# A change to a kernel

A Trainium2 kernel in raw Bass. Each change is traced through the code before it is run; then its result is given, and at the end why.

## The inputs

From the reference program:

~~~python
kernel_name = 'mk_early_fusion_d1_tok_img768_r4_0e612b'
~~~

The reference program's inputs, by name, type and shape:

~~~text
x: float32 [32, 3, 224, 224]
txt: float32 [32, 77, 192]
L0_tok_W: float32 [192, 3, 16, 16]
L0_tok_b: float32 [192]
L0_attn_dw_w: float32 [192, 1, 9]
L0_attn_pw_w: float32 [12, 16, 16]
L0_attn_pw_b: float32 [192]
L0_attn_ak_w: float32 [12, 9, 16]
L0_attn_ak_b: float32 [108]
L0_attn_pt_w: float32 [192, 192]
L0_attn_pt_b: float32 [192]
L0_ffn_Wg: float32 [192, 8]
L0_ffn_W1: float32 [8, 192, 1024]
L0_ffn_W2: float32 [8, 512, 192]
~~~

## The kernel

This version passes the check below. Parts that the changes do not touch are left out, as marked.

~~~python
import numpy as np
import concourse.bass as bass
from concourse import mybir
from contextlib import ExitStack
B, CIN, IMG, PATCH = 32, 3, 224, 16
GRID = IMG // PATCH
CURVE = 16
TI, TT, D = CURVE * CURVE, 77, 192
L = TI + TT
KC = CIN * PATCH * PATCH // 128
H, IPG, K = 12, 16, 9
PAD = (K - 1) // 2
D2 = D - 128
HA = 128 // IPG
HB = H - HA
E, TOPK, HID = 8, 2, 512
# ... lines 17 to 25 left out
BODY, HALF = 8, 3
UNITS = max(2 * k + min((E - k) * -(-TOPK * CAP // CHUNK), (TOPK * N + (E - k) * (CHUNK - 1)) // CHUNK) for k in range(E))
NHALF = UNITS % 2 + E
# ... lines 29 to 34 left out
CT = [128, 128, TT]
ROW = 2 * D + H * K
SEG, R = 32, 11
LROWS = SEG * R + 2 * PAD
GIMG = 128 // SEG
NG = B // GIMG
FULL, RL = L // R, L % R
SLICES = [(0, 6), (6, R)]
NSL = len(SLICES)
WIDE = max(b - a for a, b in SLICES)
PAIRS = [min(2 * n, R - 2) for n in range(-(-R // 2))]
AFTER = sum(r + 2 <= SLICES[0][1] for r in PAIRS)
BIG = 1e30
# ... lines 48 to 53 stand in the diff
def build(nc, x, txt, wpatch, tokb, dw, pw, pwb, akA, akB, akb, ptA, ptB, ptb, wg, wgpair, W1, W2,
          ident, lower, revrank, valid, slotbase, tokid, tiling, out):
    fp32, fp16, i32, u16 = mybir.dt.float32, mybir.dt.float16, mybir.dt.int32, mybir.dt.uint16
    ALU, ACT, AX = mybir.AluOpType, mybir.ActivationFunctionType, mybir.AxisListType
    rows = nc.dram_tensor("token_rows", (B, LROWS, ROW), fp32, kind="Internal").ap()
    xslots = nc.dram_tensor("expert_inputs", (NS + TS, XW), u16, kind="Internal").ap()
    begun = nc.dram_tensor("adds_begun", (2, BODY), i32, kind="Internal").ap()
    def wait(eng, sem, value):
        if isinstance(value, int) and value <= 0:
            return
        eng.wait_ge(sem, value)
    def settled(eng):
        eng.sem_inc(passed, 1)
    top = ExitStack()
    with top:
# ... lines 69 to 72 left out
        sb, _, sem = allocator(top)
# ... lines 74 to 93 left out
        def split_high(act, e, raw):
            if e >= EARLY:
                act.wait_ge(w_low, e - 1)
            nc.scalar.mul(w_all[:, e, 0, :], raw, WSCALE).then_inc(w_high, 1)
        def split_low(dve, e, raw, pieces=1):
            dve.wait_ge(w_high, e + 1)
            for lo in range(0, WROW, WROW // pieces):
                part = slice(lo, lo + WROW // pieces)
                ins = nc.vector.scalar_tensor_tensor(w_all[:, e, 1, part], raw[:, part], WSCALE, w_all[:, e, 0, part],
                                                     ALU.mult, ALU.subtract)
            ins.then_inc(w_low, 1)
        slab_end = slab[0] + E * 2 * WROW * 2
        def in_slab(name, shape):
            size = 4 * int(np.prod(shape[1:]))
            at = slab[0]
            slab[0] += -(-size // 32) * 32
            assert slab[0] <= slab_end
            return nc.alloc_sbuf_tensor_at(name, shape, fp32, offset=at)
# ... lines 112 to 117 left out
        with st:
            sb, pb, sem = allocator(st)
            idn = sb("identity", [128, 128])
            xb = [in_slab(f"patches{u}", [128, 2, KC * TI]) for u in range(2)]
            wp_sb = in_slab("wp_sb", [128, KC, D])
            tokb_sb = sb("tokb_sb", [128, 2 * D])
            dw_sb = sb("dw_sb", [128, 2, K])
            pw_sb = in_slab("pw_sb", [128, 2, 128])
# ... lines 126 to 139 stand in the diff
            rs = sb("rstd", [128, 2, 6])
            tmp6 = sb("tmp6", [128, 2, 6])
            cst = sb("pool_constants", [128, 4, R])
            vx = [sb(f"window_values{b}", [128, (R + 2 * PAD) * D]) for b in range(2)]
            kb = [sb(f"kb{b}", [128, R * H, K]) for b in range(2)]
            hg = [sb(f"hidden_group{b}", [128, R, D]) for b in range(2)]
            xn = sb("group_normed", [128, R, D])
            akb_sb = sb("akb_sb", [128, H * K])
            kmax = sb("kmax", [128, R * H])
            ksum = sb("ksum", [128, R * H])
# ... lines 150 to 155 stand in the diff
            stats2 = sb("stats2", [128, R, 6])
            mv2 = sb("mean_var2", [128, R, 2])
            rs2 = sb("rstd2", [128, 2, R])
# ... lines 159 to 164 left out
            NB = NBODY * BODY
# ... lines 166 to 179 left out
            bankT = [pb(f"bankT{c}") for c in range(2)]
            bankK = [pb(f"bankK{c}") for c in range(2)]
            bankL = [bankK[0], bankK[1], bankH[0]]
            prodL = [w_all[:, 2, u, 0:2 * SLICES[0][1] * D].bitcast(fp32) for u in range(2)]
            bankV = pb("bankV")
            bankN = pb("bankN")
            LG, CN = 256, 448
# ... lines 187 to 194 left out
            row_stored = [sem(f"row_stored{u}") for u in range(2)]
            conv_w_ready = sem("conv_w_ready")
# ... lines 197 to 200 left out
            ln_step, ln2_step = sem("ln_step"), sem("ln2_step")
            cst_set = sem("cst_set")
# ... lines 203 to 208 stand in the diff
            v_evac = sem("v_evac")
            kern_ready = sem("kern_ready")
# ... lines 211 to 225 left out
            idx_ready, scattered, rows_sent = sem("idx_ready"), sem("scattered"), sem("rows_sent")
            h_stored = [sem(f"h_stored{s}") for s in range(NSL)]
# ... lines 228 to 234 stand in the diff
            NCONST = 16 * (len(CONSTS) - NFIRST)
            FILLS = 3
            NFILL = 2 * FILLS
            NQ = len(PAIRS)
            NLN = 4
            LCOLS = [min(512, SLICES[0][1] * D - b * 512) for b in range(len(bankL))]
            STORES = [GIMG + int(lo < RL) for lo, _ in SLICES]
# ... lines 242 to 245 left out
            def last(p):
                return p == NPAIR - 1
            @block.sync
            def _(sp):
# ... lines 250 to 252 left out
                def load_txt(p):
                    u = p % 2
                    wait(sp, row_stored[u], 64 * (p // 2))
                    sp.dma_start(rowb[u][0:TT, 2, :, D:2 * D], txt[2 * p:2 * p + 2, :, :].rearrange("b t d -> t b d"))\
                      .then_inc(txt_loaded[u], 16)
                def store(p):
                    u = p % 2
                    sp.wait_ge(v_evac, 3 * p + 3)
                    sp.wait_ge(kern_evac, 3 * p + 3)
                    for m in range(2):
                        img = rows[2 * p + m:2 * p + m + 1, :, :]
                        sp.dma_start(img[:, PAD:PAD + TI, :].rearrange("b (c p) f -> p (b c) f", p=128),
                                     rowb[u][:, 0:2, m, :]).then_inc(row_stored[u], 16)
                        sp.dma_start(img[:, PAD + TI:PAD + L, :].rearrange("b p f -> p (b f)"),
                                     rowb[u][0:TT, 2, m, :]).then_inc(row_stored[u], 16)
                def load_window(g, u):
                    b = g % 2
                    sp.wait_ge(row_stored[u], 64 * (g + 1))
                    wait(sp, window_done, NSL * (g - 1))
                    for m in range(2 * u, 2 * u + 2):
                        seg = rows[g * GIMG + m:g * GIMG + m + 1, :, :]
                        ps = slice(m * SEG, (m + 1) * SEG)
                        body = seg[:, PAD:PAD + SEG * R, :].rearrange("b (s r) f -> (b s) r f", r=R)
                        sp.dma_start(kb[b][ps, :, :].rearrange("p (r h) k -> p r (h k)", h=H),
                                     body[:, :, 2 * D:ROW]).then_inc(vk_loaded[b], 16)
# ... lines 278 to 293 left out
                def store_slice(g, s):
                    sp.wait_ge(window_done, NSL * g + s + 1)
                    lo, hi = SLICES[s]
# ... lines 297 to 301 left out
                    for m in range(GIMG):
                        sp.dma_start(dst[m:m + 1, 0:FULL * R, :].rearrange("m (s r) d -> (m s) r d", r=R)[:, lo:hi, :],
                                     own[m * SEG:m * SEG + FULL, lo:hi, :]).then_inc(h_stored[s], 16)
# ... lines 305 to 336 left out
                for u in range(2):
                    sp.wait_ge(row_stored[u], 64 * NPAIR // 2)
# ... lines 339 to 347 left out
            def _(pool):
# ... lines 349 to 357 left out
                def layer_norm(mean, var, tmp, res, n, done, at, back=2):
                    TTn = nc.gpsimd.tensor_tensor
                    TTn(tmp[:, 0, :], var, cst[:, 1, 0:n], ALU.add).then_inc(done, 1)
                    pool.wait_ge(done, at + 1)
                    TTn(res[:, 0, :], tmp[:, 0, :], cst[:, 0, 0:n], ALU.pow).then_inc(done, 1)
                    pool.wait_ge(done, at + 2)
                    TTn(tmp[:, 1, :], mean, res[:, 0, :], ALU.mult).then_inc(done, 1)
                    pool.wait_ge(done, at + 3)
                    TTn(res[:, 1, :], tmp[:, 1, :], cst[:, back, 0:n], ALU.mult).then_inc(done, 1)
                def pair_norm(p):
                    pool.wait_ge(var_done, p + 1)
                    wait(pool, qn_ready, p)
                    layer_norm(mean[:, :], var[:, :], tmp6, rs, 6, ln_step, NLN * p, back=3)
                def slice_norm(g, s):
                    ss, n = slice(*SLICES[s]), NSL * g + s
                    pool.wait_ge(aggr2_done, n + 1)
                    wait(pool, xn_ready, n + 1 - NSL)
# ... lines 375 to 382 left out
                def scatter(g, half):
# ... lines 384 to 391 left out
                    if half:
                        pool.wait_ge(scattered, 16 * NSC * (g + 1))
                        pool.sem_inc(rows_sent, 1)
# ... lines 395 to 427 left out
            def _(act):
# ... lines 429 to 445 left out
                def moments(p):
                    u = p % 2
                    act.wait_ge(h_in_rows, 2 * p + 2)
                    act.wait_ge(txt_loaded[u], 16 * (p // 2 + 1))
                    wait(act, ln_step, NLN * p)
                    wait(act, tq_ready, 3 * p - 3)
                    settled(act)
                    def spare(n):
                        return qn[u][:, n // 2, n % 2 * D:(n % 2 + 1) * D]
                    for n in range(6):
                        ins = nc.scalar.activation(spare(n), rowb[u][:, n // 2, n % 2, D:2 * D], ACT.Identity,
                                                   scale=-1 / (D * ROOT), accum_out=mean[:, n:n + 1])
                        if n == 5:
                            ins.then_inc(mean_done, 1)
                        yield
                    act.wait_ge(mean_done, p + 1)
                    for n in range(6):
                        ins = nc.scalar.activation(spare(n), rowb[u][:, n // 2, n % 2, D:2 * D], ACT.Square,
                                                   bias=mean[:, n:n + 1], scale=1 / ROOT, accum_out=var[:, n:n + 1])
                        if n == 5:
                            ins.then_inc(var_done, 1)
                        yield
                def all_of(steps):
                    for _ in steps:
                        pass
                def normalise(p):
                    u = p % 2
                    act.wait_ge(ln_step, NLN * (p + 1))
                    wait(act, tq_ready, 3 * p - 3)
                    for c in (0, 1, 2):
                        for m in range(2):
                            parts = [(0, 0, D)] if m == 0 else [(2 * 128, 0, 128), (D, 128, D2)]
                            for to, ch, n in parts:
                                ins = nc.scalar.activation(
                                    qn[u][:, c, to:to + n], rowb[u][:, c, m, D + ch:D + ch + n], ACT.Identity,
                                    bias=rs[:, 1, 2 * c + m:2 * c + m + 1], scale=rs[:, 0, 2 * c + m:2 * c + m + 1])
                    ins.then_inc(qn_ready, 1)
                def tiles_out(p):
                    u = p % 2
                    for t in range(3):
# ... lines 486 to 492 stand in the diff
                        act.wait_ge(kern_ready, 3 * p + c + 1)
# ... lines 494 to 503 stand in the diff
                    act.wait_ge(ln2_step, NLN * (n + 1))
                    wait(act, xl_ready, n + 1 - NSL)
                    wait(act, tr_ready, NQ * g)
                    for r in range(*SLICES[s]):
                        ins = nc.scalar.activation(xn[:, r, :], hg[g % 2][:, r, :], ACT.Identity,
                                                   bias=rs2[:, 1, r:r + 1], scale=rs2[:, 0, r:r + 1])
                    ins.then_inc(xn_ready, 1)
                def high_parts(g, s):
                    act.wait_ge(xn_ready, NSL * g + s + 1)
                    if s == 0:
                        wait(act, rows_sent, g - 1)
                    ss = slice(*SLICES[s])
                    nc.scalar.copy(xrow16[g % 2][:, ss, 0:D], xn[:, ss, :]).then_inc(xh_ready, 1)
                def routing_out(g, lo, hi, beside=()):
                    for n in range(lo, hi):
                        act.wait_ge(tr_ready, NQ * g + n + 1)
                        if n == 0:
                            wait(act, lg_ready, g)
                        if n > 1:
                            act.wait_ge(routed, (NQ - 1) * g + n - 1)
                        nc.scalar.copy(xTr[n % 2][:, :], bankT[n % 2][:, 0:384]).then_inc(tr_evac, 1)
                        for _ in range(4 if beside else 0):
                            next(beside, None)
# ... lines 527 to 531 left out
                    nc.scalar.activation(ex[:, :], gap[:, :], ACT.Exp).then_inc(ex_ready, 1)
                all_of(moments(0))
                normalise(0)
# ... lines 535 to 545 stand in the diff
                        fill(1)
                    if it:
                        exponentials(it - 1)
                    tiles_out(p + 1)
                    scores_out(p)
# ... lines 551 to 560 stand in the diff
                        fill(2)
                    if not last(p + 1):
                        tiles_out(p + 2)
# ... lines 564 to 571 left out
                routing_out(NG - 2, 0, 3)
                exponentials(NG - 1)
                routing_out(NG - 2, 3, NQ)
# ... lines 575 to 580 left out
                act.wait_ge(tap_summed, K)
                for b, n in enumerate(LCOLS):
                    ins = nc.scalar.copy(hg[(NG - 1) % 2][:, :, :].rearrange("p r d -> p (r d)")[:, b * 512:b * 512 + n],
                                         bankL[b][:, 0:n])
                ins.then_inc(sum_out, 1)
                split_high(act, 2, raw_at(4))
                normalise_slice(NG - 1, 0)
                routing_out(NG - 1, 0, 2)
                high_parts(NG - 1, 0)
                routing_out(NG - 1, 2, AFTER)
                normalise_slice(NG - 1, 1)
                routing_out(NG - 1, AFTER, NQ)
# ... lines 593 to 595 left out
                    split_high(act, e, raw_at(e + 2))
            @block.vector
            def _(dve):
# ... lines 599 to 608 stand in the diff
                V.memset(base[:, :], 0.0)
                V.memset(zeros, 0.0).then_inc(zeroed, 1)
                def patches_out(p):
                    u = p % 2
                    wait(dve, row_stored[u], 64 * (p // 2))
                    for c in range(2):
                        dve.wait_ge(h_ready, 2 * p + c + 1)
                        V.tensor_tensor(rowb[u][:, c, :, D:2 * D],
                                        bankH[c][:, 0:2 * D].rearrange("p (m d) -> p m d", m=2),
                                        tokb_sb[:, :].rearrange("p (m d) -> p m d", m=2), ALU.add)\
                            .then_inc(h_in_rows, 1)
                def attend(p, t):
                    u = p % 2
# ... lines 622 to 635 stand in the diff
                    counted[0] += 1
                    return counted[0]
                def after(k):
                    dve.wait_ge(step, k)
                def softmax_top(g):
                    own = kb[g % 2]
                    dve.wait_ge(vk_loaded[g % 2], loads(g, 3))
                    kbf = own[:, :, :].rearrange("p (r h) k -> p r (h k)", h=H)
                    a = done(V.tensor_tensor(kbf, kbf, akb_sb[:, :].unsqueeze(1).to_broadcast([128, R, H * K]), ALU.add))
# ... lines 645 to 647 left out
                    V.tensor_tensor(own[:, :, :], own[:, :, :], kmax[:, :].unsqueeze(2).to_broadcast([128, R * H, K]),
                                    ALU.subtract).then_inc(sc_ready, 1)
                def softmax_end(g):
# ... lines 651 to 656 left out
                    V.tensor_tensor(own[:, :, :], own[:, :, :], krec[:, :].unsqueeze(2).to_broadcast([128, R * H, K]),
                                    ALU.mult).then_inc(weights_done, 1)
                    dve.wait_ge(weights_done, g + 1)
                def tap(g, s, k, to):
                    lo, hi = SLICES[s]
# ... lines 662 to 665 left out
                def window(g, s):
                    lo, hi = SLICES[s]
                    acc = hg[g % 2][:, lo:hi, :].rearrange("p a d -> p (a d)")
                    made, added = {}, {}
                    def mult(k):
# ... lines 671 to 688 left out
                def slice_stats(g, s):
                    settled(dve)
                    for r in range(*SLICES[s]):
                        ins = V.bn_stats(stats2[:, r, :], hg[g % 2][:, r, :])
                        if r == SLICES[s][0]:
                            ins.then_inc(window_done, 1)
# ... lines 695 to 697 left out
                    for r in range(*SLICES[s]):
                        ins = V.bn_aggr(mv2[:, r, :], stats2[:, r, :])
                    ins.then_inc(aggr2_done, 1)
                def top_two(g):
# ... lines 702 to 704 left out
                    dve.sem_inc(lg_read, 1)
# ... lines 706 to 725 left out
                    V.tensor_tensor(gap[:, :], m12[:, 1, :], m12[:, 0, :], ALU.subtract).then_inc(gap_ready, 1)
# ... lines 727 to 733 left out
                def offsets(g):
# ... lines 735 to 738 left out
                    dve.sem_inc(pre_read, 1)
                def places(g):
# ... lines 741 to 775 left out
                    wait(dve, rows_sent, g - 1)
# ... lines 777 to 785 left out
                def tile_list():
# ... lines 787 to 793 left out
                    expert, first, row, part_ = (prod[0][:, n * NB:(n + 1) * NB] for n in range(4))
# ... lines 795 to 846 left out
                    d = done(V.tensor_scalar(part_, expert, float(E - 1), None, ALU.min))
# ... lines 848 to 850 left out
                    grouped = part_.rearrange("p (i t) -> p i t", t=BODY)
                    d = done(V.tensor_tensor(grouped, grouped, places8.unsqueeze(1).to_broadcast([128, NBODY, BODY]), ALU.mult))
                    after(max(a, b, r))
                    a = done(V.tensor_tensor(half_row, half_row, half_numbers, ALU.add))
                    r = done(V.tensor_scalar(row, row, float(TS), float(NS), ALU.mult, ALU.min))
                    b = done(V.tensor_tensor(tile_first[:, :], first, unused, ALU.min))
                    after(max(a, d))
                    a = done(V.scalar_tensor_tensor(half_row, own[:, 0:1].to_broadcast([128, NHALF]), 2.0, half_row,
                                                    ALU.mult, ALU.add))
                    d = done(V.tensor_reduce(expert[:, 0:NBODY], grouped, AX.X, ALU.add))
                    after(max(a, r))
                    a = done(V.tensor_scalar(at_halves(row), half_row, float(CHUNK), float(NS), ALU.mult, ALU.min))
                    after(max(a, d))
                    a = done(V.tensor_copy(tile_row[:, :], row))
                    d = done(V.tensor_copy(tile_experts[:, :], expert[:, 0:NBODY]))
                    after(max(a, b, c, d))
# ... lines 867 to 876 stand in the diff
                        while weighted[0] <= g:
                            yield False
                        if g == 0:
                            dve.wait_ge(fill_done, 16 * NFILL)
                        for s in range(NSL):
                            for _ in window(g, s):
# ... lines 883 to 885 left out
                sums = windows()
                def part(n):
# ... lines 888 to 893 stand in the diff
                    if it:
                        patches_out(p + 1)
# ... lines 896 to 898 left out
                    if it > 1:
                        part(2)
                    attend(p, 1)
                    if it:
# ... lines 903 to 912 stand in the diff
                    if not last(p + 1):
                        patches_out(p + 2)
                    part(6)
                    attend(p + 1, 1)
                    part(8)
# ... lines 918 to 924 stand in the diff
                part(2 * NSL * K)
                softmax_top(g)
                softmax_end(g)
                own = window(g, 1)
                for k in range(K):
# ... lines 930 to 939 left out
                    if k >= 1:
                        next(own)
                        next(own)
# ... lines 943 to 956 left out
            def _(pe):
                T_ = nc.tensor
                def patch(p):
                    u = p % 2
                    pe.wait_ge(x_loaded[u], 16 * (p // 2 + 1))
                    for c in range(2):
                        wait(pe, h_in_rows, 2 * p + c - 1)
                        for m in range(2):
                            for kc in range(KC):
                                mm = T_.matmul(bankH[c][:, m * D:(m + 1) * D],
                                               xb[u][:, m, kc * TI + c * 128:kc * TI + c * 128 + 128],
                                               wp_sb[:, kc, :], start=(kc == 0), stop=(kc == KC - 1))
                        mm.then_inc(h_ready, 1)
                def transposes(p):
                    u = p % 2
                    pe.wait_ge(qn_ready, p + 1)
                    for t in range(3):
                        wait(pe, qT_done, 3 * p + t - 1)
                        for c in range(3):
                            T = CT[c]
                            mm = T_.transpose(bankT[(u + t) % 2][:, c * 128:c * 128 + T],
                                              qn[u][0:T, c, TILE_AT[t]:TILE_AT[t] + 128], idn[0:T, 0:T])
                        mm.then_inc(tq_ready, 1)
                def conv(p, t, beside=None, at=()):
# ... lines 981 to 1002 stand in the diff
                    wait(pe, kern_evac, 3 * p + c)
                    if c == 0 and p > 3:
                        if p % 2:
                            pe.wait_ge(lg_read, p // 2 - 1)
                        wait(pe, pre_read, p // 2 - 2)
                    T, n = CT[c], HA * K
                    for t in range(3):
                        mm = T_.matmul(bankN[0:T, t * n:(t + 1) * n], ca[u][:, t, 128 * c:128 * c + T],
                                       (akB_sb if t == 2 else akA_sb)[:, :], start=True, stop=True)
                    mm.then_inc(kern_ready, 1)
                def logits(g, p):
                    pe.wait_ge(qT_done, 3 * min(p + 1, NPAIR))
                    pe.wait_ge(kern_evac, 3 * p)
                    wait(pe, pre_read, g)
                    for n, r in enumerate(PAIRS):
                        have = sum(r + 1 >= hi for _, hi in SLICES) + 1
                        pe.wait_ge(xn_ready, NSL * g + have)
                        if n > 1:
                            pe.wait_ge(tr_evac, NQ * g + n - 1)
                        for i in range(3):
                            mm = T_.transpose(bankT[n % 2][:, i * 128:(i + 1) * 128],
                                              xn[:, r:r + 2, :].rearrange("p r d -> p (r d)")[:, i * 128:(i + 1) * 128],
                                              idn[:, :])
                        mm.then_inc(tr_ready, 1)
# ... lines 1027 to 1029 left out
                    route(g, NQ - 1).then_inc(lg_ready, 1)
                    yield
                def route(g, n):
                    r = PAIRS[n]
                    pe.wait_ge(tr_evac, NQ * g + n + 1)
# ... lines 1035 to 1037 left out
                    mm = T_.matmul(bankN[:, LG + r * E:LG + (r + 2) * E], xTr[n % 2][:, 128:256], wgP[:, :], start=False,
                                   stop=True)
                    if n < NQ - 1:
                        mm.then_inc(routed, 1)
                    return mm
                def counts_before(g):
                    pe.wait_ge(cnt_ready, g + 1)
                    pe.wait_ge(kern_evac, 3 * min(2 * g + 6, NPAIR))
                    T_.matmul(bankN[:, CN:CN + 16], low_sb[:, :], cnt[:, :], start=True, stop=True)
                    T_.matmul(bankN[:, CN + 16:CN + 32], ones[:, 0:128], cnt[:, :], start=True, stop=True)\
# ... lines 1048 to 1054 left out
                pe.wait_ge(conv_w_ready, 1)
                for it in range(NG):
                    p, h = 2 * it, it - 2
                    router = logits(h, p + 1) if it > 1 else None
                    for t in range(3):
                        conv(p, t)
# ... lines 1061 to 1063 left out
                    transposes(p + 1)
                    for c in range(3):
# ... lines 1066 to 1074 stand in the diff
                    if not last(p + 1):
                        transposes(p + 2)
                    for c in range(3):
# ... lines 1078 to 1081 left out
                for _ in logits(h, NPAIR):
# ... lines 1083 to 1087 left out
                for b, n in enumerate(LCOLS):
                    T_.matmul(bankL[b][:, 0:n], idn[:, :], hgf[:, b * 512:b * 512 + n], start=True, stop=False)
                for k in range(K):
                    pe.wait_ge(tap_made, k + 1)
                    for b, n in enumerate(LCOLS):
                        mm = T_.matmul(bankL[b][:, 0:n], idn[:, :], prodL[k % 2][:, b * 512:b * 512 + n],
                                       start=False, stop=(k == K - 1))
                    mm.then_inc(tap_summed, 1)
# ... lines 1096 to 1101 left out
        with st:
            sb, pb, sem = allocator(st)
            NX, NY, NMETA, SPARE = 4, 2, 4, 16
# ... lines 1105 to 1149 left out
            def _(sp):
                def body(i, tiles):
                    for t in range(tiles):
# ... lines 1153 to 1156 left out
                        wait(sp, up_ready, NJ * (n - NX + 1))
# ... lines 1158 to 1160 left out
                        sp.dma_start(xT[b][:, 0:3 * nch * CHUNK].rearrange("p (q s) -> p q s", q=3),
                                     tile[:, 0:META].bitcast(fp16), transpose=True).then_inc(xT_loaded[b], 16)
                        wait(sp, meta_done, n - NX + 1)
# ... lines 1164 to 1169 left out
            def _(pool):
# ... lines 1171 to 1195 left out
            def _(act):
                def body(i, tiles):
                    for t in range(tiles):
# ... lines 1199 to 1204 left out
                        def high(j):
                            act.wait_ge(prod_done, NJ * n + j + 1)
                            if j == 0:
                                wait(act, y_ready, n - 1)
                            nc.scalar.copy(hh[v][:, j, 0:s], hf[j % 2][:, 0:s]).then_inc(hi_done, 1)
                        for j in range(NJ):
                            act.wait_ge(gate_ready, NJ * n + j + 1)
                            wait(act, prod_done, NJ * n + j - 1)
# ... lines 1213 to 1219 left out
            def _(dve):
                V = nc.vector
                def evac_y(i, t):
                    n, v = BODY * i + t, t % 2
                    wait(dve, added[t % NY], adds(t % NY, i, t - NY + 1))
                    dve.wait_ge(y_ready, n + 1)
                    for c in range(chunks(i, t)):
                        last = V.tensor_scalar(yb[t % NY][:, c, :], bankY[v][:, c * D:(c + 1) * D],
                                               wsl[t % NMETA][:, c, :], None, ALU.mult)
                    last.then_inc(y_evac, 1)
                def body(i, tiles):
                    for t in range(tiles):
# ... lines 1232 to 1235 left out
                        wait(dve, added[before % NY], adds(before % NY, i, before + 1))
                        word = slot_meta[b][:, 0:nch, :].bitcast(fp32)
                        V.tensor_copy(meta[t % NMETA][:, 0:nch, :], slot_meta[b][:, 0:nch, :].bitcast(i32)[:, :, 0:1])
                        wait(dve, meta_done, n)
                        V.scalar_tensor_tensor(mine[:, 0:nch, :], word[:, :, 3:4], tile_rank[:, bass.ds(n, 1)], word[:, :, 2:3],
                                               ALU.is_equal, ALU.mult).then_inc(mine_done, 1)
# ... lines 1242 to 1245 left out
                        for j in range(NJ):
                            dve.wait_ge(silu_done, NJ * n + j + 1)
                            dve.wait_ge(up_ready, NJ * n + j + 1)
                            wait(dve, lo_done, NJ * n + j - 1)
# ... lines 1250 to 1265 left out
            def _(pe):
                T_ = nc.tensor
                def up(i, t, at):
# ... lines 1269 to 1275 left out
                    for j in range(NJ):
                        for half, o, ready in ((1, bankG[j % 2][:, 0:s], gate_ready), (0, bankU[j][:, 0:s], up_ready)):
                            if half:
                                wait(pe, silu_done, NJ * n + j - 1)
                            else:
                                wait(pe, prod_done, NJ * (n - 1) + j + 1)
                            lo = half * HID + j * 128
# ... lines 1283 to 1286 left out
                            T_.matmul(o, w(1, F1 + lo), both, start=False, stop=True).then_inc(ready, 1)
                def down(i, t, at):
# ... lines 1289 to 1292 left out
                    wait(pe, y_evac, n - 1)
                    for c in range(chunks(i, t)):
                        cs = slice(c * CHUNK, (c + 1) * CHUNK)
                        o = bankY[v][:, c * D:(c + 1) * D]
                        for j in range(NJ):
                            T_.matmul(o, hh[v][:, j, cs], w(0, j), start=(j == 0), stop=False)
                            T_.matmul(o, hh[v][:, j, cs], w(1, j), start=False, stop=False)
                            mm = T_.matmul(o, hl[v][:, j, cs], w(0, j), start=False, stop=(j == NJ - 1))
# ... lines 1301 to 1303 left out
                def body(i, tiles):
# ... lines 1305 to 1309 left out
                    for t in range(tiles):
                        at = weights_of(experts, t)
# ... lines 1312 to 1331 left out
def _layout(a):
# ... lines 1333 to 1365 left out
    half = (nth % BODY == HALF) & (nth >= BODY) & (nth < BODY * (NHALF + 1))
# ... lines 1367 to 1391 left out
~~~

## The check

Each version is built for the chip and then run in the instruction-level simulator with its race detector on. The run must end, and the outputs must be finite and agree with the reference within bounds. A version can fail by a data race, a semaphore race, a deadlock, NaN or inf, wrong values, a read of memory that it has not written, or a refusal by the build. The simulator fills memory that was never written with NaN and refuses most reads of bytes that still belong to an earlier tile. The race detector takes semaphore waits and drains, with what follows from them, as order. Queue order serves between TensorE's matmuls and transposes, except in the row-tile case below; on another engine it does not order a compute instruction's write after an earlier compute instruction's read, whatever the distance. It also counts as data races, when nothing orders them, two engines on one PSUM bank and 32-partition quadrant, reads included; two matmuls from different row tiles of one tiling mode into one bank and quadrant; and two Pool instructions in which different Q7 cores both read or both write the same 16 partitions, the cores being counted from each operand's start partition. A wait on an engine's compute instruction covers its earlier compute instructions. Most reads of SBUF or PSUM bytes last written under another tensor's name are refused, padding included.

## Change 1, to the kernel above

~~~diff
--- before.py
+++ after.py
@@ -48,6 +48,7 @@
 LOB, LOA, META = D, D + D2, 2 * D
 XW = META + 8
 WSCALE = 64.0
+CSCALE = 256.0
 F1, NJ = 2 * HID, HID // 128
 EARLY, MIDDLE = 3, 5
 WROW = 2 * F1 + NJ * D
@@ -126,14 +127,16 @@
             pwb_sb = sb("pwb_sb", [128, 2])
             akA_sb = in_slab("akA_sb", [128, HA * K])
             akB_sb = in_slab("akB_sb", [128, 2 * HB * K])
-            ptA_sb = in_slab("ptA_sb", [128, D])
-            ptB_sb = sb("ptB_sb", [128, 2 * D])
-            ptb_sb = sb("ptb_sb", [128, 2 * D])
-            conv_w = in_slab("conv_w", [128, 2, K, 128])
+            pt16 = sb("value_weights", [128, 2, 3 * D], fp16)
+            bias16 = sb("value_bias", [96, 2 * D], fp16)
+            pick = sb("bias_rows", [96, 128], fp16)
+            conv_w = in_slab("conv_w", [128, 2, K * 128])[:, :, :].rearrange("p t f -> p (t f)").bitcast(fp16)\
+                .rearrange("p (t s k c) -> p t s k c", t=2, s=2, c=128)
             rowb = [in_slab(f"rowbuf{u}", [128, 3, 2, ROW]) for u in range(2)]
             qn = [in_slab(f"normed{u}", [128, 3, 2 * D]) for u in range(2)]
             TILE_AT = [0, 2 * 128, 128]
-            qT = [in_slab(f"normedT{u}", [128, 3, L + 2 * PAD]) for u in range(2)]
+            qT = [in_slab(f"normedT{u}", [128, 3, L + 2 * PAD])[:, :, :].rearrange("p t f -> p (t f)").bitcast(fp16)
+                  .rearrange("p (s t f) -> p s t f", s=2, t=3) for u in range(2)]
             ca = [in_slab(f"conv_attn{u}", [128, 3, L]) for u in range(2)]
             mean = sb("scaled_minus_mean", [128, 6])
             var = sb("variance", [128, 6])
@@ -150,6 +153,9 @@
             krec = sb("krec", [128, R * H])
             prod = [sb(f"prod{n}", [128, WIDE * D]) for n in range(2)]
             zeros = kb[0][:, :, :].rearrange("p a k -> p (a k)")[:, 0:ROW]
+            conv32 = vx[1][:, 0:2 * K * 128].rearrange("p (t k c) -> p t k c", t=2, k=K)
+            pt32 = vx[1][:, 2 * K * 128:2 * K * 128 + 3 * D]
+            ptb32 = vx[1][:, 2 * K * 128 + 3 * D:2 * K * 128 + 5 * D]
             EMPTY = FILL_ROWS * XW // 2
             raw0 = vx[(NG - 2) % 2][:, 0:WROW]
             empty = [prod[v][:, 0:EMPTY].bitcast(u16).rearrange("p (j f) -> p j f", f=XW) for v in range(2)]
@@ -203,6 +209,7 @@
             qn_ready = sem("qn_ready")
             tq_ready = sem("tq_ready")
             qT_done = sem("qT_done")
+            low_done = sem("low_done")
             key_ready = sem("key_ready")
             ca_done = sem("ca_done")
             v_ready = sem("v_ready")
@@ -228,7 +235,7 @@
             block = st.enter_context(nc.Block())
             CONSTS = [(idn[:, :], ident), (wp_sb[:, :, :], wpatch), (tokb_sb[:, :], tokb), (dw_sb[:, :, :], dw),
                       (pw_sb[:, :, :], pw), (pwb_sb[:, :], pwb), (akA_sb[:, :], akA), (akB_sb[:, :], akB),
-                      (ptA_sb[:, :], ptA), (ptB_sb[:, :], ptB), (ptb_sb[:, :], ptb),
+                      (pt32[:, 0:D], ptA), (pt32[:, D:3 * D], ptB), (ptb32, ptb),
                       (akb_sb[:, :], akb), (wgA[:, :], wg[0:128, :]), (wgP[:, :], wgpair), (wgC[:, :], wg[D2:D, :]), (low_sb[:, :], lower),
                       (rev[:, :], revrank), (val[:, :], valid), (sbase[:, :], slotbase), (tid[:, :], tokid), (tl[:, :], tiling)]
             NFIRST = 3
@@ -486,7 +493,15 @@
                         act.wait_ge(tq_ready, 3 * p + t + 1)
                         if t == 0:
                             wait(act, ca_done, 3 * p - 3)
-                        nc.scalar.copy(qT[u][:, t, PAD:PAD + L], bankT[(u + t) % 2][:, 0:L]).then_inc(qT_done, 1)
+                        nc.scalar.copy(qT[u][:, 0, t, PAD:PAD + L], bankT[(u + t) % 2][:, 0:L])
+                        nc.scalar.copy(ca[u][:, t, :], bankT[(u + t) % 2][:, 0:L]).then_inc(qT_done, 1)
+                def values_out(p, t):
+                    u, T = p % 2, CT[t]
+                    act.wait_ge(v_ready, 3 * p + t + 1)
+                    if t == 0:
+                        wait(act, row_stored[u], 64 * (p // 2))
+                    nc.scalar.mul(rowb[u][0:T, t, :, 0:D], bankV[0:T, 0:2 * D].rearrange("p (m d) -> p m d", m=2),
+                                  1 / CSCALE).then_inc(v_evac, 1)
                 def scores_out(p):
                     u = p % 2
                     for c in range(3):
@@ -494,10 +509,10 @@
                         if c == 0:
                             wait(act, row_stored[u], 64 * (p // 2))
                         T = CT[c]
-                        nc.scalar.copy(rowb[u][0:T, c, :, 2 * D:2 * D + HA * K],
-                                       bankN[0:T, 0:2 * HA * K].rearrange("p (m k) -> p m k", m=2))
-                        nc.scalar.copy(rowb[u][0:T, c, :, 2 * D + HA * K:ROW],
-                                       bankN[0:T, 2 * HA * K:2 * H * K].rearrange("p (m k) -> p m k", m=2))\
+                        nc.scalar.mul(rowb[u][0:T, c, :, 2 * D:2 * D + HA * K],
+                                      bankN[0:T, 0:2 * HA * K].rearrange("p (m k) -> p m k", m=2), 1 / CSCALE)
+                        nc.scalar.mul(rowb[u][0:T, c, :, 2 * D + HA * K:ROW],
+                                      bankN[0:T, 2 * HA * K:2 * H * K].rearrange("p (m k) -> p m k", m=2), 1 / CSCALE)\
                           .then_inc(kern_evac, 1)
                 def normalise_slice(g, s):
                     n = NSL * g + s
@@ -535,11 +550,25 @@
                 tiles_out(0)
                 for it in range(NG):
                     p = 2 * it
-                    all_of(moments(p + 1))
+                    second = moments(p + 1)
+                    if it:
+                        values_out(p, 0)
+                    for _ in range(6):
+                        next(second)
+                    if it:
+                        values_out(p, 1)
+                    all_of(second)
                     if it > 1:
                         normalise_slice(it - 2, 0)
+                    if it == 0:
+                        normalise(1)
+                        values_out(0, 0)
+                        values_out(0, 1)
+                    values_out(p, 2)
+                    if it > 1:
                         high_parts(it - 2, 0)
-                    normalise(p + 1)
+                    if it:
+                        normalise(p + 1)
                     if it == 0:
                         act.wait_ge(empty_set, 2)
                         fill(0)
@@ -551,10 +580,15 @@
                     if it > 1:
                         normalise_slice(it - 2, 1)
                     following = () if last(p + 1) else moments(p + 2)
+                    values_out(p + 1, 0)
                     if it > 1:
-                        routing_out(it - 2, 0, NQ, following)
+                        routing_out(it - 2, 0, 3, following)
+                        values_out(p + 1, 1)
+                        routing_out(it - 2, 3, NQ, following)
                     else:
                         all_of(following)
+                        values_out(p + 1, 1)
+                    values_out(p + 1, 2)
                     if not last(p + 1):
                         normalise(p + 2)
                     if it == 0:
@@ -599,10 +633,13 @@
                 V = nc.vector
                 V.memset(fulls[:, :, :], 0.0)
                 for u in range(2):
-                    V.memset(qT[u][:, :, :], 0.0)
+                    V.memset(qT[u][:, :, :, :], 0.0)
                     V.memset(rowb[u][:, 2, :, D:2 * D], 0.0)
                 for n in range(2):
                     V.memset(xrow[n][:, :, META:XW], 0)
+                V.memset(pick[:, :], 0.0)
+                for n in range(3):
+                    V.memset(pick[32 * n:32 * n + 1, :], 1.0)
                 V.memset(empty[0], 0)
                 V.memset(empty[1], 0)
                 V.memset(ones[:, :], 1.0)
@@ -622,14 +659,14 @@
                     dve.wait_ge(key_ready, 3 * p + t + 1)
                     wait(dve, kern_ready, 3 * p - 3)
                     V.scalar_tensor_tensor(ca[u][:, t, :], bankK[(u + t) % 2][:, 0:L],
-                                           pwb_sb[:, t // 2:t // 2 + 1], qT[u][:, t, PAD:PAD + L],
+                                           pwb_sb[:, t // 2:t // 2 + 1], ca[u][:, t, :],
                                            ALU.add, ALU.mult).then_inc(ca_done, 1)
-                    T = CT[t]
-                    dve.wait_ge(v_ready, 3 * p + t + 1)
-                    V.tensor_tensor(rowb[u][0:T, t, :, 0:D],
-                                    bankV[0:T, 0:2 * D].rearrange("p (m d) -> p m d", m=2),
-                                    ptb_sb[0:T, :].rearrange("p (m d) -> p m d", m=2), ALU.add)\
-                        .then_inc(v_evac, 1)
+                def low_tiles(p):
+                    u = p % 2
+                    dve.wait_ge(qT_done, 3 * p + 3)
+                    wait(dve, v_ready, 3 * p - 3)
+                    V.tensor_tensor(qT[u][:, 1, :, PAD:PAD + L], ca[u][:, :, :], qT[u][:, 0, :, PAD:PAD + L],
+                                    ALU.subtract).then_inc(low_done, 1)
                 counted = [0]
                 def done(ins):
                     ins.then_inc(step, 1)
@@ -867,10 +904,33 @@
                 dve.wait_ge(first_loaded, 16 * NFIRST)
                 patches_out(0)
                 dve.wait_ge(const_loaded, NCONST)
+                a = done(V.tensor_scalar(pw_sb[:, :, :], pw_sb[:, :, :], CSCALE, None, ALU.mult))
+                after(a)
                 for t in range(2):
-                    for k in range(K):
-                        ins = V.tensor_scalar(conv_w[:, t, k, :], pw_sb[:, t, :], dw_sb[:, t, k:k + 1], None, ALU.mult)
-                ins.then_inc(conv_w_ready, 1)
+                    a = done(V.tensor_tensor(conv32[:, t, :, :], pw_sb[:, t, :].unsqueeze(1).to_broadcast([128, K, 128]),
+                                             dw_sb[:, t, :].unsqueeze(2).to_broadcast([128, K, 128]), ALU.mult))
+                b = done(V.tensor_scalar(pt32, pt32, CSCALE, None, ALU.mult))
+                c = done(V.tensor_scalar(ptb32, ptb32, CSCALE, None, ALU.mult))
+                done(V.tensor_scalar(pwb_sb[:, :], pwb_sb[:, :], CSCALE, None, ALU.mult))
+                after(max(a, b, c))
+                for t in range(2):
+                    a = done(V.tensor_copy(conv_w[:, t, 0, :, :], conv32[:, t, :, :]))
+                b = done(V.tensor_copy(pt16[:, 0, :], pt32))
+                c = done(V.tensor_copy(bias16[:, :], ptb32[0:96, :]))
+                after(max(a, b, c))
+                for t in range(2):
+                    V.tensor_tensor(conv_w[:, t, 1, :, :], conv32[:, t, :, :], conv_w[:, t, 0, :, :], ALU.subtract)
+                V.tensor_tensor(pt16[:, 1, :], pt32, pt16[:, 0, :], ALU.subtract)
+                for n in range(1, 3):
+                    for m in range(n, 3):
+                        ps = slice(32 * m, 32 * m + 32)
+                        c = done(V.tensor_tensor(ptb32[ps, :], ptb32[ps, :], bias16[ps, :], ALU.subtract))
+                    after(c)
+                    for m in range(n, 3):
+                        ps = slice(32 * m, 32 * m + 32)
+                        c = done(V.tensor_copy(bias16[ps, :], ptb32[ps, :]))
+                    after(c)
+                dve.sem_inc(conv_w_ready, 1)
                 weighted = [0]
                 def windows():
                     for g in range(NG - 1):
@@ -888,6 +948,7 @@
                     while n and next(sums, False):
                         n -= 1
                 patches_out(1)
+                low_tiles(0)
                 for it in range(NG):
                     p, g, h = 2 * it, it - 1, it - 2
                     attend(p, 0)
@@ -903,10 +964,14 @@
                         softmax_top(g)
                     attend(p, 2)
                     if it > 1:
-                        part(14)
+                        part(9)
+                        low_tiles(p + 1)
+                        part(5)
                     if it:
                         softmax_end(g)
                         weighted[0] = it
+                    if it < 2:
+                        low_tiles(p + 1)
                     if it == 1:
                         part(12)
                     attend(p + 1, 0)
@@ -918,7 +983,10 @@
                     attend(p + 1, 2)
                     if it > 1:
                         top_two(h)
-                    part(9 if it > 1 else 15)
+                    part(6 if it > 1 else 10)
+                    if not last(p + 1):
+                        low_tiles(p + 2)
+                    part(3 if it > 1 else 5)
                 g, h = NG - 1, NG - 2
                 offsets(h - 1)
                 places(h - 1)
@@ -981,22 +1049,31 @@
                     u = p % 2
                     pe.wait_ge(qT_done, 3 * p + t + 1)
                     wait(pe, ca_done, 3 * p + t - 1)
-                    for k in range(K):
-                        mm = T_.matmul(bankK[(u + t) % 2][:, 0:L], conv_w[:, t // 2, k, :],
-                                       qT[u][:, t, k:k + L], start=(k == 0), stop=(k == K - 1))
-                        if k == K - 1:
-                            mm.then_inc(key_ready, 1)
-                        if k in at:
-                            next(beside)
+                    n = 0
+                    for part_, half in ((0, 0), (1, 0), (0, 1)):
+                        if half:
+                            pe.wait_ge(low_done, p + 1)
+                        for k in range(K):
+                            mm = T_.matmul(bankK[(u + t) % 2][:, 0:L], conv_w[:, t // 2, part_, k, :],
+                                           qT[u][:, half, t, k:k + L], start=(n == 0), stop=(n == 3 * K - 1))
+                            if n == 3 * K - 1:
+                                mm.then_inc(key_ready, 1)
+                            if n in at:
+                                next(beside)
+                            n += 1
                 def values(p, c):
                     u = p % 2
                     pe.wait_ge(qT_done, 3 * p + 3)
                     wait(pe, v_evac, 3 * p + c)
                     T, lo = CT[c], PAD + 128 * c
-                    T_.matmul(bankV[0:T, 0:D], qT[u][:, 0, lo:lo + T], ptA_sb[:, :], start=True, stop=False)
-                    T_.matmul(bankV[0:T, D:2 * D], qT[u][:, 1, lo:lo + T], ptA_sb[:, :], start=False, stop=False)
-                    T_.matmul(bankV[0:T, 0:2 * D], qT[u][:, 2, lo:lo + T], ptB_sb[:, :], start=False, stop=True)\
-                      .then_inc(v_ready, 1)
+                    T_.matmul(bankV[0:T, 0:2 * D], pick[:, 0:T], bias16[:, :], start=True, stop=False)
+                    for half, parts in ((0, (0, 1)), (1, (0,))):
+                        for t, cols, ws in ((0, slice(0, D), slice(0, D)), (1, slice(D, 2 * D), slice(0, D)),
+                                            (2, slice(0, 2 * D), slice(D, 3 * D))):
+                            for part_ in parts:
+                                mm = T_.matmul(bankV[0:T, cols], qT[u][:, half, t, lo:lo + T], pt16[:, part_, ws],
+                                               start=False, stop=(half == 1 and t == 2))
+                    mm.then_inc(v_ready, 1)
                 def scores(p, c):
                     u = p % 2
                     pe.wait_ge(ca_done, 3 * p + 3)
@@ -1066,9 +1143,9 @@
                         scores(p, c)
                     conv(p + 1, 0)
                     values(p + 1, 0)
-                    conv(p + 1, 1, router, (1, 3, 5) if it > 1 else ())
+                    conv(p + 1, 1, router, (4, 13, 22) if it > 1 else ())
                     values(p + 1, 1)
-                    conv(p + 1, 2, router, (1, 3, 5, 7) if it > 1 else ())
+                    conv(p + 1, 2, router, (2, 10, 18, 26) if it > 1 else ())
                     values(p + 1, 2)
                     if p + 3 < NPAIR:
                         patch(p + 3)
~~~

### Trace

**Step 1. Hunks in order.**
- Adds `CSCALE = 256.0`.
- `ptA_sb`, `ptB_sb` and `ptb_sb` go. `pt16`, `bias16` and `pick` (fp16) come. `conv_w` and `qT` become fp16 high and low halves.
- `conv32`, `pt32` and `ptb32` are views of `vx[1]`, and `CONSTS` loads into `pt32` and `ptb32`.
- Adds semaphore `low_done`.
- ACT: `tiles_out` also writes `ca`. `values_out` reads `bankV`, writes `rowb` and increments `v_evac`. `scores_out` scales. The loop order changes.
- DVE: memsets of `qT` and `pick`, `attend` in place on `ca`, `low_tiles`, weight preparation, new `part` splits.
- PE: `conv` has 27 matmuls, `values` has 1 + 9, and the router positions move.

**Step 2. Shapes.** L = 333, so a `qT` row is 341 and 3·341 = 1023 words = 2046 halves = 2·3·341. `conv_w` has 2·1152 words = 4608 halves = 2·2·9·128. `vx[1]` has 19·192 = 3648 words. The views end at 2304, 2880 and 3264, so they fit. The slab packs 90112 bytes: patches 24576, `wp_sb` to 29184, `pw_sb` to 30208, `akA`/`akB` to 30784, `conv_w` to 40000, `rowb` to 63616, `qn` to 72832, `qT` to 81024, `ca` to 89024. It fits. Outside the slab the change is +2304 +768 +256 −1536 −1536 = +256 bytes. The full total cannot be formed from the printed lines.

**Step 3. Can the staging in `vx[1]` be overwritten early?** `load_window(1, u)` has `wait(sp, window_done, 0)`, which is no wait. It does wait `row_stored[u] >= 128`. That needs `store`, then `v_evac`, then PE after `conv_w_ready`. `dve.sem_inc(conv_w_ready, 1)` follows `after(c)`, and a wait on that copy covers every earlier DVE instruction, the unmarked low-part subtractions among them. `raw0` is `vx[0]`. Closed.

**Step 4. Weight preparation.** Scaling `pw_sb` is followed by `after(a)`. The `conv32`, `pt32` and `ptb32` writes are followed by `after(max(a, b, c))` before the copies, and another wait precedes the subtractions. For n = 1, partitions 32–95 take the residual. For n = 2, partitions 64–95 take the second residual, each stage with `after(c)`. `pick` has ones in rows 0, 32 and 64, so its product with `bias16` sums three parts of 256·bias. The `pwb_sb` scaling is outside the first maximum, but later `after` waits cover it before `attend` reads it.

**Step 5. Values.** The key is 256·(w·q), `pwb` is 256 times, and `scores_out` divides by 256. `akb` is added later, unscaled. Values divide likewise. The dropped term is low·low. The halves stay within fp16 range at these scales for ordinary weights. `attend` has one PSUM input, and fp16 meets fp16 in every new matmul. The mixed fp32/fp16 subtraction has the same form as `split_low`.

**Step 6. `ca` has a new writer.** Does `tiles_out(p)` overwrite `ca[u]` while `scores(p-2)` reads it? Its `tq_ready` wait is on transposes that PE issues after `scores(p-2)`. PE matmuls complete in program order, as the Trainium skill's "TensorE: Matmul & The Clock Gate" states. `attend(p-2)` is covered by `ca_done >= 3p-3`. The same `tq_ready` wait covers `conv` and `values` reading `qT[u]`.

**Step 7. Does `attend` write `ca` while `low_tiles` still reads it on the same engine?** `attend(p, 0)` waits `key_ready`, and its matmul is issued after `pe.wait_ge(low_done, p + 1)`. That closes the write after read. ACT's `ca` data reach `low_tiles` through `qT_done >= 3p+3`. The padding of the low half is zeroed by the four-index memset, and the step waits order that before `low_tiles`.

**Step 8. `bankV`.** PE `values(p, c)` waits `v_evac >= 3p+c`, and ACT waits `v_ready >= 3p+t+1`. The first matmul covers all 384 columns with `start=True`, and the later ones accumulate. DVE no longer touches this bank. `rowb` is guarded by `row_stored[u]` at t = 0. Clean.

**Step 9. Deadlock, it = 0.** ACT: `moments(1)` needs `patches_out(1)`, which DVE issues before `low_tiles(0)`. Then come `normalise(1)` and `values_out(0, 0..2)`. PE meets `low_done` 1 and goes on through the values. `tiles_out(1)` gives `qT_done` 6, `low_tiles(1)` gives `low_done` 2, and `conv(1, 0)` finishes. `moments(2)` stands before `values_out(1, 1)`. It needs `patches_out(2)`, which needs `attend(1, 0)`, `key_ready` 4 and `store(0)` with `v_evac` 3. All are available.

**Step 10. Middle trip, it = 4, p = 8.** `values_out(8, 0)` releases `values(8, 1)`. Six moments need `patches_out(9)`, issued after `attend(8, 0)`. `values_out(8, 1)` releases `values(8, 2)`. Does `low_tiles(9)` after `part(9)` come too early? `tiles_out(9)` needs slice 0 of window 2. Window 2 had 6+8+9 = 23 steps in the trip before, against 38 for two slices. `exponentials(3)` follows `softmax_top(3)`, which DVE has passed. Slice 1 gets 2+9+5 more, 39 in all, before `normalise_slice(2, 1)` must end.

**Step 11. Router.** Three `next` calls at 4, 13, 22 and four at 2, 10, 18, 26 make seven, as before. ACT evacuates routing 0–2 before `values_out(p+1, 1)`, enough for the next call's `tr_evac`. Routing 3 follows, and PE is then in `conv(p+1, 2)`, past `values(p+1, 1)`. `values(p+1, 2)` waits `v_evac` 3(p+1)+2, already given. At it = 7, `following` is `()` and `low_tiles(p+2)` is skipped. No cycle appears.

**Step 12. `pick` memsets.** `V.memset(pick[:, :], 0.0)` is followed at once by memsets of rows 0, 32 and 64 on the same engine, with no wait. This is a write after a write. The stated check names a write after an earlier read as unordered. The Trainium skill does not say that two DVE writes swap, and its VectorE page measures stale reads only. This stays an open doubt. PE reads `pick` only after `conv_w_ready`.

**Step 13. Weighing.** Buffers, scales, PSUM order and waits close. Two doubts remain: the unwaited overlapping memsets of `pick` (a possible data race) and the 256 bytes of growth. The riskiest new access is `attend` overwriting `ca` behind `low_tiles`, closed by `pe.wait_ge(low_done, p + 1)`. The forecast is a pass.

Verdict before the run: it passes the check (chance of passing: 68 in 100).

### Result

The version failed with a data race.

~~~text
RaceCondition: Single-core race (core 0)
WRITE(bias_rows) without proper synchronization with prior op WRITE(bias_rows) which is DVE instruction #8, but this WRITE is only synchronized with DVE instructions through #0.
Prior Instruction I-2689 : DVE Memset out=[dt.uint32@bias_rows_set:[[64, 96], [1, 64]]] mode=Const constant=0 
Current Instruction I-2690 : DVE Memset out=[dt.float16@bias_rows_set:[[128, 1], [1, 128]]] mode=Const constant=15360 
~~~

## Trying a fix

Step 12 left this doubt open: `bias_rows` is `pick`; I-2689 zeros all 96 rows as DVE instruction #8, and I-2690 writes 15360, fp16 1.0, on one row. A repair needs a wait between them; the existing `after(a)` supplies it.

~~~diff
--- before.py
+++ after.py
@@ -639,6 +639,4 @@
                     V.memset(xrow[n][:, :, META:XW], 0)
                 V.memset(pick[:, :], 0.0)
-                for n in range(3):
-                    V.memset(pick[32 * n:32 * n + 1, :], 1.0)
                 V.memset(empty[0], 0)
                 V.memset(empty[1], 0)
@@ -907,4 +905,6 @@
                 a = done(V.tensor_scalar(pw_sb[:, :, :], pw_sb[:, :, :], CSCALE, None, ALU.mult))
                 after(a)
+                for n in range(3):
+                    V.memset(pick[32 * n:32 * n + 1, :], 1.0)
                 for t in range(2):
                     a = done(V.tensor_tensor(conv32[:, t, :, :], pw_sb[:, t, :].unsqueeze(1).to_broadcast([128, K, 128]),
~~~

The `pw_sb` scaling follows the zero memset on the vector engine, so `after(a)` covers that memset before the three disjoint rows are set. Later `after` waits cover the rows before `conv_w_ready` lets PE read `pick`. No space or semaphore count changes. The remaining risk is a second fault behind the first, in the new ACT order or the 96-row bias matmul; a pass is more likely. Chance of passing: 80 in 100.

The patched version passed the check.

The pass confirms that an order between the zero fill and the ones was missing, and that nothing behind it fails the check; the patched version was not run on a chip. The patch cures the fault: it moves three memsets behind a wait that already stood there. It adds no wait and gives up only their early place in the setup. They could equally stand behind the next `after(max(a, b, c))`, since PE reads `pick` only behind `conv_w_ready`.

## Why change 1 failed

The rule comes from the stated check, and the message confirms it for two DVE writes: semaphore waits and drains count as order, and between compute instructions queue order serves only TensorE's matmuls and transposes, except for two matmuls from different row tiles of one tiling mode into one bank and quadrant. Two overlapping DVE writes therefore need a wait or a drain between them. Rows 32 and 64 overlap the zero fill just as row 0 does. Nothing protected these lines before the change, because `pick` is new with it.

Harm on a chip is unclear. The VectorE page measures stale same-engine read-after-write and says that an instruction that is not held may start early. By that page's model the memsets of rows 32 and 64 are held, since each starts in another quadrant than the write before it. Only the memset of row 0 is not held, and zeros landing last there would drop the first part of the bias (not run).

The trace in hindsight. Step 12 found the exact pair and left it "an open doubt", and step 13 then forecast a pass. Step 12 reasoned that the check "names a write after an earlier read as unordered" and so might spare a write after a write. It also looked to the VectorE page for proof that two writes swap. The question was what orders them: the check counts waits and drains, and between compute instructions it grants queue order only to TensorE's matmuls and transposes, the row-tile case excepted.

Step 4 took the ones in rows 0, 32 and 64 as settled, although they depend on that order. It did see that the chain on `bias16` and `ptb32` separates each overlapping stage with `after(c)`, which is the discipline missing here.

The slab sum of 89024 against 90112 bytes and the growth of 256 bytes recount correctly. The patched version keeps that growth, so the second doubt was no fault.

To carry over. When a change fills a buffer and then patches part of it on the same queue of an engine other than TensorE, look for a semaphore wait or a drain between the two writes. Under this check, queue order outside TensorE does not order overlapping writes, even for setup memsets.
